# A change to a kernel

A Trainium2 kernel in Tile for eight cores. Each change is traced through the code before it is run; then its result is given, and at the end why.

## The inputs

From the reference program:

~~~python
kernel_name = 'mk_adaln_d2_jaxref_r8_d7e0b1'
~~~

The reference program's inputs, by name, type and shape, before any split over the cores:

~~~text
L0_attn_x: bfloat16 [1, 2048, 128]
L0_attn_W_q: bfloat16 [128, 128]
L0_attn_W_dkv: bfloat16 [128, 32]
L0_attn_W_uk: bfloat16 [32, 128]
L0_attn_W_uv: bfloat16 [32, 128]
L0_attn_W_o: bfloat16 [128, 128]
L0_attn_ln_gamma: bfloat16 [32]
L0_attn_ln_beta: bfloat16 [32]
L0_ffn_Wr: bfloat16 [8, 128]
L0_ffn_W1: bfloat16 [8, 128, 512]
L0_ffn_W2: bfloat16 [8, 512, 128]
L0_c: bfloat16 [1, 128]
L0_wmod: bfloat16 [128, 768]
L1_attn_Wq: bfloat16 [16, 8, 8]
L1_attn_Wk: bfloat16 [16, 8, 8]
L1_attn_Wv: bfloat16 [16, 8, 8]
L1_attn_Wo: bfloat16 [128, 128]
L1_ffn_gate_w: bfloat16 [8, 128]
L1_ffn_expert_gate: bfloat16 [8, 352, 128]
L1_ffn_expert_up: bfloat16 [8, 352, 128]
L1_ffn_expert_down: bfloat16 [8, 128, 352]
L1_ffn_shared_gate: bfloat16 [352, 128]
L1_ffn_shared_up: bfloat16 [352, 128]
L1_ffn_shared_down: bfloat16 [128, 352]
L1_c: bfloat16 [1, 128]
L1_wmod: bfloat16 [128, 768]
~~~

## The kernel

This version passes the check below. Parts that the changes do not touch are left out, as marked.

~~~python
import math
from contextlib import ExitStack, nullcontext
import numpy as np
import concourse.bass as bass
import concourse.tile as tile
from concourse import mybir
FP32 = mybir.dt.float32
FP16 = mybir.dt.float16
BF16 = mybir.dt.bfloat16
U32 = mybir.dt.uint32
I32 = mybir.dt.int32
AF = mybir.ActivationFunctionType
ALU = mybir.AluOpType
AX = mybir.AxisListType
T, D, H, HD, NC = 2048, 128, 16, 8, 8
Q = T // NC
EPS = 1e-5
GROUPS = [list(range(8))]
BIG = -30000.0
ALL = ("core_a", "core_b", "hbm")
def input_shard_spec():
    return {f"L1_ffn_expert_{n}": (ALL, None, None) for n in ("gate", "up", "down")}
def _tables():
    inv = (1.0 / 10000.0 ** (np.arange(4, dtype=np.float32) / np.float32(4))).astype(np.float32)
    s4 = 8.0 ** -0.25
    rope = np.zeros((NC, 128, 2, Q), np.float32)
    amask = np.zeros((NC, 128, 128), np.float16)
    col = np.zeros((NC, 128, 24), np.float32)
# ... lines 29 to 57 left out
    thr = np.tile(512.0 * np.arange(9, dtype=np.float32)[None], (128, 1))
    iota8 = np.tile(np.arange(8, dtype=np.float32)[None], (128, 1))
    tri = (np.arange(128)[:, None] < np.arange(128)[None, :]).astype(np.float32)
    misc = np.concatenate([bd, thr, iota8, tri, np.eye(128, dtype=np.float32)], axis=1)
    return rope, amask, col, bmask.reshape(128, 64), misc
def kernel(tc, ins, outs):
# ... lines 64 to 71 left out
    V, S, G, PE = nc.vector, nc.scalar, nc.gpsimd, nc.tensor
    pid = nc.sync.partition_id()
    with ExitStack() as st:
        wp = st.enter_context(tc.tile_pool(name="w", bufs=1))
        sp = st.enter_context(tc.tile_pool(name="s", bufs=2))
        def wt(shape, dt, name):
            return wp.tile(shape, dt, name=name)
# ... lines 79 to 91 left out
        misc = wt([128, 16 + 9 + 8 + 128 + 128], FP32, "misc")
        nc.scalar.dma_start(out=misc[:], in_=misc_d[:, :])
        bd, thr, iota8 = misc[:, 0:16], misc[:, 16:25], misc[:, 25:33]
        tri, idf = misc[:, 33:161], misc[:, 161:289]
# ... lines 96 to 99 left out
        lng = wt([32, 2], BF16, "lng")
# ... lines 101 to 104 left out
        col = wt([128, 24], FP32, "col")
        nc.sync.dma_start(out=col[:], in_=col_d[:, :, :][bass.ds(pid, 1)].rearrange("o p f -> (o p) f"))
        rope = wt([128, 2, Q], FP32, "rope")
        nc.sync.dma_start(out=rope[:], in_=rope_d[:, :, :, :][bass.ds(pid, 1)].rearrange("o p a f -> (o p) a f"))
        wq = wt([128, 128], BF16, "wq")
# ... lines 110 to 112 left out
        raw = {}
        for n in ("gate", "up"):
            ra = wt([128, 2, 2, 128], BF16, f"raw_{n}a")
            rb = wt([96, 2, 128], BF16, f"raw_{n}b")
            raw[n] = (ra, rb)
        rdn = wt([128, 2, 352], BF16, "raw_down")
        for j, pre in ((1, "expert"), (0, "shared")):
            for n in ("gate", "up", "down"):
                src = ins[f"L1_ffn_{pre}_{n}"]
                src = src[0] if j else src[:, :]
                if n == "down":
                    nc.sync.dma_start(out=rdn[:, j], in_=src)
                else:
                    nc.sync.dma_start(out=raw[n][0][:, j], in_=src[0:256, :].rearrange("(c p) d -> p c d", p=128))
                    nc.sync.dma_start(out=raw[n][1][:, j], in_=src[256:352, :])
        am = wt([128, 128], FP16, "am")
        nc.sync.dma_start(out=am[:], in_=amask_d[:, :, :][bass.ds(pid, 1)].rearrange("o p f -> (o p) f"))
        bm = wt([128, 2, 32], FP16, "bm")
        nc.sync.dma_start(out=bm[:], in_=bmask_d[:, :].rearrange("p (a b) -> p a b", a=2))
        id16 = wt([128, 128], FP16, "id16")
        nc.sync.dma_start(out=id16[:], in_=id16_d[:, :])
        wo = [wt([128, 128], BF16, f"wo{l}") for l in range(2)]
        nc.sync.dma_start(out=wo[0][:], in_=ins["L0_attn_W_o"][:, :])
        nc.sync.dma_start(out=wo[1][:], in_=ins["L1_attn_Wo"][:, :])
        wqkv1 = wt([128, 3, 8], BF16, "wqkv1")
        for j, n in enumerate("qkv"):
            nc.sync.dma_start(out=wqkv1[:, j], in_=ins[f"L1_attn_W{n}"][:, :, :].rearrange("h d e -> (h d) e"))
        rt = [wt([8, 128], BF16, f"rt{l}") for l in range(2)]
        nc.sync.dma_start(out=rt[0][:], in_=ins["L0_ffn_Wr"][:, :])
        nc.sync.dma_start(out=rt[1][:], in_=ins["L1_ffn_gate_w"][:, :])
        w1 = wt([128, 8, 512], BF16, "w1")
        w2 = wt([128, 8, 4, 128], BF16, "w2")
        def load_ffn0():
            V.tensor_copy(w1[0:1, 0, 0:1], kvf[0:1, 1, 0:1])
            V.tensor_copy(w1[0:1, 4, 0:1], kvf[0:1, 1, 0:1])
            for e in range(0, 8, 2):
                V.tensor_copy(w2[0:1, e, 0, 0:1], kvf[0:1, 1, 0:1])
            for hh in range(2):
                es = slice(4 * hh, 4 * hh + 4)
                nc.sync.dma_start(out=w1[:, es], in_=ins["L0_ffn_W1"][es].rearrange("e d f -> d e f"))
            for hh in range(4):
                es = slice(2 * hh, 2 * hh + 2)
                nc.sync.dma_start(out=w2[:, es], in_=ins["L0_ffn_W2"][es].rearrange("e (c p) d -> p e c d", p=128))
        econst = wt([128, 16], FP32, "econst")
        nhalf = wt([128, 2], FP32, "nhalf")
        G.memset(nhalf[:], -0.5)
        G.memset(econst[:], math.e)
        idb_t = wt([128, 128], BF16, "idb")
        idb = idb_t[:]
        okcnt = wt([1, 1], I32, "okcnt")
        junk = wt([128, 2], FP32, "junk")
        bq = wt([128, 128], FP16, "bq")
        ones32 = wt([128, 128], FP32, "ones32")
        m16 = [wt([128, 2, 128], FP16, f"m16_{i}") for i in range(4)]
        vv = wt([128, 16, 16, 9], BF16, "vv")
        pts = [wt([128, 16, 2, Q], BF16, f"pt{i}") for i in range(2)]
        def padded(src, name):
            dst = wt([src.shape[0], 2, 2, 8, 16], BF16, name)
            G.memset(dst[:], 0.0)
            sv = src[:].rearrange("p (f h d) -> p f h d", f=2, h=8)
            G.tensor_copy(dst[:, 0, :, :, 0:8], sv)
            G.tensor_copy(dst[:, 1, :, :, 0:4], sv[:, :, :, 4:8])
            G.tensor_copy(dst[:, 1, :, :, 4:8], sv[:, :, :, 0:4])
            return dst
        def fills():
            for i in range(4):
                G.memset(m16[i][:], 0.0)
            G.memset(vv[:, :, :, 8:9], 1.0)
            for i in range(2):
                for p in range(8):
                    lo = 128 * (p // 4)
                    if 32 * p > lo:
                        G.memset(pts[i][:, 2 * p : 2 * p + 2, :, lo : 32 * p], 0.0)
            G.memset(bq[:], 0.0)
            G.tensor_copy(bq[:, 0:16], bm[:, 0, 0:16])
            G.memset(ones32[:], 1.0)
        def silu_cols(l, pool):
            c32 = sp.tile([128, 4], FP32, name="c32")
            V.tensor_copy(c32[:, 0:1], cvec[:, l : l + 1])
            S.activation(c32[:, 1:2], c32[:, 0:1], AF.Exp, scale=-1.0)
            V.tensor_scalar(c32[:, 2:3], c32[:, 1:2], 1.0, None, ALU.add)
            V.reciprocal(c32[:, 3:4], c32[:, 2:3])
            cs = wt([128, 128], FP16, f"cs{l}")
            V.tensor_scalar(cs[:], c32[:, 0:1].to_broadcast([128, 128]), c32[:, 3:4], None, ALU.mult)
            mc = wt([128, 4], FP32, f"mc{l}")
            gr = wt([128, 2, 128], FP32, f"gr{l}")
            ps = pool.tile([128, 512], FP32, name="ps_m", tag="misc")
            for j, k in enumerate((0, 1, 3, 4)):
                PE.matmul(ps[:, j : j + 1], wmod[l][:, 128 * k : 128 * k + 128], cs[:, 0:1], start=True, stop=True)
            V.tensor_copy(mc[:], ps[:, 0:4])
            V.tensor_scalar(mc[:, 1:4:2], mc[:, 1:4:2], 1.0, None, ALU.add)
            return mc, lambda: gates(l, cs, gr, pool)
        def gates(l, cs, gr, pool):
            ps = pool.tile([128, 512], FP32, name="ps_g", tag="misc")
            for j, k in enumerate((2, 5)):
                PE.matmul(ps[:, 128 + 128 * j : 256 + 128 * j], cs[:], wmod[l][:, 128 * k : 128 * k + 128], start=True, stop=True)
            graw = sp.tile([128, 2, 128], FP32, name="graw")
            V.tensor_copy(graw[:], ps[:, 128:384].rearrange("p (a b) -> p a b", a=2))
            sg = sp.tile([128, 2, 128], FP32, name="sgn")
            V.tensor_scalar(sg[:], graw[:], 0.0, 2.0, ALU.is_ge, ALU.mult)
            ng = sp.tile([128, 2, 128], FP32, name="nabs")
            V.tensor_scalar(ng[:], graw[:], -1.0, None, ALU.mult)
            V.tensor_tensor(ng[:], ng[:], graw[:], ALU.max)
            V.tensor_scalar(ng[:], ng[:], 0.25, None, ALU.max)
            V.scalar_tensor_tensor(gr[:], sg[:], -1.0, ng[:], ALU.add, ALU.mult)
            woa = wt([128, 128], FP16, f"woa{l}")
            V.tensor_tensor(woa[:], wo[l][:], gr[:, 0], ALU.mult)
            return gr, woa
        def norm(src, name):
            n, f = src.shape[1], src.shape[2]
            bs = sp.tile([128, 2, 6], FP32, name="bs")
            mv = sp.tile([128, 2, 2], FP32, name="mv")
            for t in range(n):
                V.bn_stats(bs[:, t], src[:, t])
                V.bn_aggr(mv[:, t], bs[:, t])
            rs = sp.tile([128, 2], FP32, name="rs")
            G.tensor_scalar(rs[:], mv[:, :, 1], EPS, None, ALU.add)
            G.tensor_tensor(rs[:], rs[:], nhalf[:], ALU.pow)
            xn = sp.tile([128, n, f], FP32, name=name)
            for t in range(n):
                V.tensor_scalar(xn[:, t], src[:, t], mv[:, t, 0:1], rs[:, t : t + 1], ALU.subtract, ALU.mult)
            return xn
        def ht(xn, mc, j, pool, want32=False, tag1="misc", tag2="misc", hfirst=False, **kw):
            ps = [pool.tile([128, 512], FP32, name="ps_t0", tag=tag1, **(kw if tag1 == tag2 else {})), pool.tile([128, 512], FP32, name="ps_t1", tag=tag2, **kw)]
            h = sp.tile([128, Q], FP16, name="hT")
            h32 = sp.tile([128, Q], FP32, name="hT32") if want32 else None
            half = [slice(128 * t, 128 * t + 128) for t in range(2)]
            for t in range(2):
                PE.transpose(ps[t][:, 0:128], xn[:, t], idf)
            bias, scale = mc[:, j : j + 1], mc[:, j + 1 : j + 2]
            if hfirst:
                for out in (h, h32):
                    S.activation(out[:, half[0]], ps[0][:, 0:128], AF.Identity, bias=bias, scale=scale)
                    V.tensor_scalar(out[:, half[1]], ps[1][:, 0:128], scale, bias, ALU.mult, ALU.add)
            elif want32:
                for t in range(2):
                    S.activation(h[:, half[t]], ps[t][:, 0:128], AF.Identity, bias=bias, scale=scale)
                    V.tensor_scalar(h32[:, half[1 - t]], ps[1 - t][:, 0:128], scale, bias, ALU.mult, ALU.add)
            else:
                S.activation(h[:, half[0]], ps[0][:, 0:128], AF.Identity, bias=bias, scale=scale)
                V.tensor_scalar(h[:, half[1]], ps[1][:, 0:128], scale, bias, ALU.mult, ALU.add)
            return h, h32
        kv = wt([128, 3, 8, Q], FP16, "kv")
        kvf = kv[:].rearrange("p h r f -> p h (r f)")
        def perm(ap):
            return ap.rearrange("p (i b) -> p b i", b=16)
        def unp(ap):
            return ap.rearrange("p (b i) -> p b i", i=16)
        def gather(kmine, vmine):
            with tc.collective(replica_groups=GROUPS, shared_outs=[kv[:]], sems=3) as cc:
                srcs = (kmine[:, 0], vmine[:], kmine[:, 1])
                for sem, slot, src in zip(cc.sems, (0, 2, 1), srcs):
                    cc.remote_dma_broadcast_einops(kv[:, slot], src, remote_sem=sem, repeat="R p f -> S p R f")
                for sem, slot in zip(cc.sems, (0, 2, 1)):
                    cc.wait_inc(sem, 16, acquire=[kv[:, slot]])
        def heat(ps, n):
            for _ in range(n):
                PE.matmul(ps, idb, w1[:, 0, 0:256], start=True, stop=True, skip_group_check=True)
        def attention(qm, woa, xres, xname, sub=False, warm=None):
            with tc.tile_pool(name="ps_s", bufs=3, space=bass.MemoryType.PSUM) as pss, tc.tile_pool(
                name="ps_a", bufs=1, space=bass.MemoryType.PSUM
            ) as psa:
                acc = psa.tile([128, 2, 16, 9], FP32, name="acc")
                groups = [(f, i, sd) for f in range(2) for sd in range(2) for i in range(2)]
                qe = {}
                def fill(f, sd, unit, q_ap):
                    ps = pss.tile([128, 2, 512], FP32, name="S")
# ... lines 280 to 304 left out
                def run(*gens):
                    live = list(gens)
                    while live:
                        live = [x for x in live if next(x, 0) is None]
                mxa = {}
                def mfill(n, unit):
                    f, i, sd = groups[n]
                    return fill(f, sd, unit, qm[:, f, i])
                def efill(n, unit):
                    f, i, sd = groups[n]
                    return fill(f, sd, unit, qe[n])
                def mstep(n, unit, views, via_act):
                    for p, ps in zip(unit, views):
                        if p == 0:
                            mxa[n] = sp.tile([128, 2, 2, Q], FP16, name="mx")
                            S.activation(mxa[n][:], ps, AF.Copy)
                            continue
                        a = mxa[n][:, :, :, 32 * p : Q]
                        if via_act and p < 4:
                            cp = sp.tile([128, 2, 2, Q], FP16, name="mcp")
                            S.activation(cp[:, :, :, 32 * p : Q], ps, AF.Copy)
                            ps = cp[:, :, :, 32 * p : Q]
                        V.tensor_tensor(a, ps, a, ALU.max)
                mfs = {}
                def mf_a(n):
                    mfs[n] = mm = sp.tile([128, 2, Q], FP16, name="mm")
                    V.tensor_tensor(mm[:], mxa[n][:, :, 0], mxa[n][:, :, 1], ALU.max)
                def mf_b(n):
                    f, i, sd = groups[n]
                    mm = mfs[n]
                    tp = psa.tile([128, 2, 2, 128], FP16, name="tp")
                    for g in range(2):
                        for t in range(2):
                            PE.transpose(tp[:, t, g], mm[:, g, 128 * t : 128 * t + 128], id16[:])
                    V.tensor_reduce(
                        m16[2 * sd + i][:].rearrange("p t (g c) -> p t g c", g=4)[:, :, 2 * sd : 2 * sd + 2, 16 * i + 8], tp[:], AX.X, ALU.max, negate=True
                    )
                def mf_d(n):
                    f, i, sd = groups[n]
                    tq = psa.tile([128, 2, 2, 128], FP16, name="tp")
                    for t in range(2):
                        PE.transpose(tq[:, 0, t], m16[2 * sd + i][:, t], id16[:])
                    qe[n] = sp.tile([128, Q], FP16, name="qe", bufs=3)
                    V.tensor_tensor(qe[n][:].rearrange("p (t q) -> p t q", t=2), tq[:, 0], qm[:, f, i].rearrange("p (t q) -> p t q", t=2), ALU.add)
                def estep(n, unit, views):
                    pt = pts[n % 2]
                    for p, ps in zip(unit, views):
                        S.activation(pt[:, 2 * p : 2 * p + 2, :, 32 * p : Q].rearrange("p e g q -> p g e q"), ps, AF.Exp)
# ... lines 353 to 370 left out
                def load_vv():
                    for bq in range(2):
                        tp = pss.tile([128, 2, 512], FP32, name="S")[:].rearrange("p a b -> p (a b)").bitcast(FP16)
                        for bb in range(8):
                            b = 8 * bq + bb
                            PE.transpose(tp[:, 128 * bb : 128 * bb + 128], kvf[:, 2, bass.ds(b, 128, 16)], id16[:])
                        src = tp[:, 0:1024].rearrange("p (b h d) -> p b h d", b=8, h=16)
                        S.activation(vv[:, 8 * bq : 8 * bq + 8, :, 0:8], src, AF.Copy)
                def vv_piece(j):
                    tp = psa.tile([128, 2, 2, 128], FP16, name="tp")[:].rearrange("p a b c -> p (a b) c")
                    for bb in range(4):
                        PE.transpose(tp[:, bb], kvf[:, 2, bass.ds(4 * j + bb, 128, 16)], id16[:])
                    V.tensor_copy(vv[:, 4 * j : 4 * j + 4, :, 0:8], tp.rearrange("p b (h d) -> p b h d", h=16))
                def mfirst(*ns):
                    f, _, sd = groups[ns[0]]
                    ps = pss.tile([128, 2, 512], FP32, name="S")
# ... lines 387 to 431 left out
                    def quota(k, es):
                        done[es] = done.get(es, 0) + 1
                        return done[es] <= 2
# ... lines 435 to 457 left out
                with tc.manual_schedule():
                    hs = pss.tile([128, 2, 512], FP32, name="S")[:, 0, 0:256]
                    if sub:
                        okv = sp.tile([128, 2, 2, 16], FP32, name="okv")
                        V.tensor_scalar(okv[:, 0], acc[:, :, :, 8], 1e30, None, ALU.is_le)
                        V.tensor_scalar(okv[:, 1], acc[:, :, :, 8], 1e-25, None, ALU.is_ge)
                        okr = sp.tile([128, 1], FP32, name="okr")
                        V.tensor_reduce(okr[:], okv[:].rearrange("p a t h -> p (a t h)"), AX.X, ALU.min)
                        okp = psa.tile([128, 2, 2, 128], FP16, name="tp")[:].rearrange("p a b c -> p (a b c)").bitcast(FP32)
                        PE.matmul(okp[0:1, 0:1], okr[:], ones32[:, 0:1], start=True, stop=True)
                        V.tensor_copy(okcnt[:], okp[0:1, 0:1])
                    li = sp.tile([128, 2, 16], FP32, name="li")
                    V.reciprocal(li[:], acc[:, :, :, 8])
                    o = sp.tile([128, 2, 16, 8], FP16, name="o")
# ... lines 472 to 474 left out
                    tp = psa.tile([128, 2, 2, 128], FP16, name="tp")
                    for t in range(2):
                        PE.transpose(tp[:, 0, t], o[:, t].rearrange("p h d -> p (h d)"), id16[:])
                    ot = sp.tile([128, 2, 128], FP16, name="ot")
                    V.tensor_copy(ot[:], tp[:, 0])
                    heat(hs, 2)
                    ps = pss.tile([128, 2, 512], FP32, name="S")
# ... lines 482 to 485 left out
                return xo
        def mask_q(qr, qm):
            for i in range(2):
                V.tensor_scalar(qm[:, :, i], qr[:], col[:, i : i + 1], None, ALU.mult)
        def top2(lg, name, then=None):
            mx = sp.tile([128, 2, 8], FP32, name="t2v")
            ix = sp.tile([128, 2, 8], U32, name="t2i")
            for t in range(2):
                V.max(mx[:, t], lg[:, t])
            if then is not None:
                then(mx)
            for t in range(2):
                V.max_index(ix[:, t], mx[:, t], lg[:, t])
            ixf = sp.tile([128, 2, 8], FP32, name="t2f")
            V.tensor_copy(ixf[:], ix[:])
            oh = sp.tile([128, 2, 2, 8], FP32, name=name)
            V.tensor_tensor(
                oh[:],
                iota8.unsqueeze(1).unsqueeze(1).to_broadcast([128, 2, 2, 8]),
                ixf[:].rearrange("p t k -> p k t")[:, 0:2].unsqueeze(3).to_broadcast([128, 2, 2, 8]),
                ALU.is_equal,
            )
            return oh, mx
        def router_w(l, pool):
            r16 = sp.tile([8, 128], FP32, name="r32")
            V.tensor_copy(r16[:], rt[l][:])
            ps = pool.tile([128, 512], FP32, name="ps_r", tag="misc")
            PE.transpose(ps[:, 0:8], r16[:], idf[0:8, 0:8])
            rT = wt([128, 8], FP32, f"rT{l}")
            V.tensor_copy(rT[:], ps[:, 0:8])
            return rT
        wsh = wt([128, 3, 384], FP16, "wsh")
        wmy = wt([128, 3, 384], FP16, "wmy")
        wex = wt([128, 8, 3, 384], FP16, "wex")
        def expert_weights(pw):
            for dst in (wsh, wmy):
                G.memset(dst[:, 0:2, 352:384], 0.0)
                G.memset(dst[:, 2, 256:384], 0.0)
            for j, dst in ((1, wmy), (0, wsh)):
                for k, n in enumerate(("gate", "up")):
                    ra, rb = raw[n]
                    ps = pw.tile([128, 1024], BF16, name="wtp", tag="wtp")
                    for c in range(2):
                        PE.transpose(ps[:, 128 * c : 128 * c + 128], ra[:, j, c], idb)
                    PE.transpose(ps[:, 256:352], rb[:, j], idb[0:96, 0:96])
                    S.activation(dst[:, k, 0:352], ps[:, 0:352], AF.Copy)
                ps = pw.tile([128, 1024], BF16, name="wtp", tag="wtp")
                for c in range(3):
                    w = 128 if c < 2 else 96
                    PE.transpose(ps[0:w, 128 * c : 128 * c + 128], rdn[:, j, 128 * c : 128 * c + w], idb)
                V.tensor_tensor(
                    dst[:, 2, 0:256].rearrange("p (c d) -> p c d", c=2),
                    ps[:, 0:256].rearrange("p (c d) -> p c d", c=2),
                    gr1[:, 1].unsqueeze(1).to_broadcast([128, 2, 128]),
                    ALU.mult,
                )
                V.tensor_tensor(dst[0:96, 2, 256:384], ps[0:96, 256:384], gr1[0:96, 1], ALU.mult)
        with tc.tile_pool(name="ps0", bufs=2, space=bass.MemoryType.PSUM) as p0:
            xn = norm(x[:], "xn")
            wka = padded(wuk, "wka")
            mc0, rest0 = silu_cols(0, p0)
            h, _ = ht(xn, mc0, 0, p0)
            pl = p0.tile([128, 512], FP32, name="pl", tag="misc")
            for t in range(2):
                PE.matmul(pl[:, 32 * t : 32 * t + 32], h[:, 128 * t : 128 * t + 128], wdkv[:], start=True, stop=True)
            lat = sp.tile([128, 2, 32], FP32, name="lat")
            V.tensor_copy(lat[:], pl[:, 0:64].rearrange("p (t f) -> p t f", t=2))
            latn = norm(lat[:], "latn")
            plt = p0.tile([128, 512], FP32, name="plt", tag="misc")
            for t in range(2):
                PE.transpose(plt[0:32, 128 * t : 128 * t + 128], latn[:, t], idf)
            lng32 = sp.tile([32, 2], FP32, name="lng32")
            V.tensor_copy(lng32[:], lng[:])
            latT = sp.tile([32, Q], FP16, name="latT")
            V.tensor_scalar(latT[:], plt[0:32, 0:Q], lng32[:, 0:1], lng32[:, 1:2], ALU.mult, ALU.add)
            def rope_proj(wa, src, out, addc):
                t1 = sp.tile([128, 2, Q], FP32, name="rp1")
                t2 = sp.tile([128, 2, Q], FP32, name="rp2")
                for a, tt in ((0, t1), (1, t2)):
                    pk = p0.tile([128, 512], FP32, name="pk", tag="misc")
                    for f in range(2):
                        PE.matmul(
                            pk[:, Q * f : Q * f + Q], wa[:, a, f].rearrange("p h d -> p (h d)"), src[:], start=True, stop=True
                        )
                    V.tensor_tensor(
                        tt[:],
                        pk[:].rearrange("p (f q) -> p f q", f=2),
                        rope[:, a].unsqueeze(1).to_broadcast([128, 2, Q]),
                        ALU.mult,
                    )
                if addc is None:
                    V.tensor_tensor(out[:], t1[:], t2[:], ALU.add)
                else:
                    for f in range(2):
                        V.scalar_tensor_tensor(perm(out[:, f]), unp(t1[:, f]), addc, unp(t2[:, f]), ALU.add, ALU.add)
            kmine = wt([128, 2, Q], FP16, "kmine")
            rope_proj(wka, latT, kmine, col[:, 4:5])
            pv = p0.tile([128, 512], FP32, name="pv", tag="misc")
            PE.matmul(pv[:, 0:Q], wuv[:], latT[:], start=True, stop=True)
            vmine = wt([128, Q], FP16, "vmine")
            S.activation(perm(vmine[:]), unp(pv[:, 0:Q]), AF.Copy)
            gather(kmine, vmine)
            load_ffn0()
            qr = sp.tile([128, 2, Q], FP16, name="qr")
            wqa = padded(wq, "wqa")
            rope_proj(wqa, h, qr, None)
            qm = wt([128, 2, 2, Q], FP16, "qm")
            mask_q(qr, qm)
            fills()
            V.tensor_copy(idb_t[:], idf)
            mc1, rest1 = silu_cols(1, p0)
            gr1, woa1 = rest1()
            expert_weights(p0)
            gr0, woa0 = rest0()
            rT0 = router_w(0, p0)
            rT1 = router_w(1, p0)
        w2g = wt([128, 8, 4, 128], FP16, "w2g")
        wbd = wt([128, 3, 2, 8, 16], BF16, "wbd")
        G.memset(wbd[:], 0.0)
        for j in range(3):
            for f in range(2):
                G.tensor_tensor(
                    wbd[:, j, f, :, 0:8],
                    wqkv1[:, j].unsqueeze(1).to_broadcast([128, 8, 8]),
                    bd[:, 8 * f : 8 * f + 8].unsqueeze(2).to_broadcast([128, 8, 8]),
                    ALU.mult,
                )
        with tc.collective(replica_groups=GROUPS, shared_outs=[wex[:]], sems=1) as cc:
            cc.remote_dma_broadcast_einops(wex[:], wmy[:], remote_sem=cc.sems[0], repeat="R p k f -> S p R k f")
            cc.wait_inc(cc.sems[0], 16, acquire=[wex[:]])
        wvb = wt([128, 16, 8], BF16, "wvb")
        G.tensor_copy(wvb[:], wbd[:, 2, :, :, 0:8].rearrange("p f h d -> p (f h) d"))
        for e in range(8):
            G.tensor_tensor(w2g[:, e], w2[:, e], gr0[:, 1].unsqueeze(1).to_broadcast([128, 4, 128]), ALU.mult)
        x1 = attention(qm, woa0, x, "x1", warm=AF.Gelu)
        gT = {}
        with tc.tile_pool(name="ps1", bufs=1, space=bass.MemoryType.PSUM) as p1:
            oha = wt([128, 8, 2, 8], FP32, "oha")
            yps = [p1.tile([128, 2, 2, 128], FP32, name=f"yp{j}") for j in range(4)]
            hs = yps[3][:, 0].rearrange("p t d -> p (t d)")
            with tc.manual_schedule():
                xn = norm(x1[:], "xn")
                heat(hs, 14)
                h, h32 = ht(xn, mc0, 2, p1, want32=True, tag2="hp", bufs=3)
                heat(hs, 5)
            wgt = sp.tile([128, 2, 2], FP32, name="wgt")
            acts = {}
            def l0_up(e):
                acts[e] = sp.tile([128, 4, Q], BF16, name="act0", bufs=3)
                for cpair in range(2):
                    hp = p1.tile([128, 512], FP32, name="hp", bufs=3)
                    for c2 in range(2):
                        c = 2 * cpair + c2
                        PE.matmul(hp[:, Q * c2 : Q * c2 + Q], w1[:, e, 128 * c : 128 * c + 128], h[:], start=True, stop=True)
                    S.activation(acts[e][:, 2 * cpair : 2 * cpair + 2], hp[:].rearrange("p (c q) -> p c q", c=2), AF.Gelu)
            def l0_down(e):
                for t in range(2):
                    for c in range(4):
                        PE.matmul(
                            yps[e // 2][:, e % 2, t],
                            acts[e][:, c, 128 * t : 128 * t + 128],
                            w2g[:, e, c],
                            start=(e % 2 == 0 and t == 0 and c == 0),
                            stop=(c == 3),
                            skip_group_check=True,
                        )
            def route():
                lgp = p1.tile([128, 512], FP32, name="lgp", tag="misc")
                for t in range(2):
                    PE.matmul(lgp[:, 8 * t : 8 * t + 8], h32[:, 128 * t : 128 * t + 128], rT0[:], start=True, stop=True)
                lg = sp.tile([128, 2, 8], FP32, name="lg")
                V.tensor_copy(lg[:], lgp[:, 0:16].rearrange("p (t e) -> p t e", t=2))
                oh, mx = top2(lg, "oh0")
                ohs = sp.tile([128, 2, 8], FP32, name="ohs")
                V.tensor_tensor(ohs[:], oh[:, 0], oh[:, 1], ALU.add)
                with tc.collective(replica_groups=GROUPS, shared_outs=[oha[:]], sems=1) as cc:
                    cc.remote_dma_broadcast_einops(
                        oha[:].rearrange("p r t e -> p r (t e)"),
                        ohs[:].rearrange("p t e -> p (t e)"),
                        remote_sem=cc.sems[0],
                        repeat="R p f -> S p R f",
                    )
                    cc.wait_inc(cc.sems[0], 16, acquire=[oha[:]])
                dv = sp.tile([128, 2], FP32, name="dv")
                V.tensor_tensor(dv[:], mx[:, :, 1], mx[:, :, 0], ALU.subtract)
                G.tensor_tensor(dv[:], econst[:, 0:2], dv[:], ALU.pow)
                ds1 = sp.tile([128, 2], FP32, name="ds1")
                V.tensor_scalar(ds1[:], dv[:], 1.0, None, ALU.add)
                V.reciprocal(wgt[:, 0], ds1[:])
                V.tensor_tensor(wgt[:, 1], wgt[:, 0], dv[:], ALU.mult)
                return oh
            def positions(oh):
                tot = sp.tile([128, 2, 8], FP32, name="tot")
                V.tensor_reduce(tot[:], oha[:].rearrange("p r t e -> p t e r"), AX.X, ALU.add)
                les = sp.tile([128, 8, 2, 8], FP32, name="les")
# ... lines 681 to 686 left out
                lsum = sp.tile([128, 2, 8], FP32, name="lsum")
                V.tensor_reduce(lsum[:], les[:].rearrange("p r t e -> p t e r"), AX.X, ALU.add)
                rk = p1.tile([128, 512], FP32, name="rk", tag="misc")
# ... lines 690 to 692 left out
                cn = sp.tile([128, 8, 2], FP32, name="cn")
                V.tensor_copy(cn[:], rk[:, 32:48].rearrange("p (t e) -> p e t", t=2))
                rp = sp.tile([128, 2, 8], FP32, name="rp")
                V.tensor_tensor(rp[:], rk[:, 0:16].rearrange("p (t e) -> p t e", t=2), lsum[:], ALU.add)
                sc = sp.tile([128, 8, 2], FP32, name="scn")
# ... lines 698 to 701 left out
                pm = sp.tile([128, 2, 2, 8], FP32, name="pm")
                V.tensor_tensor(pm[:], rp[:].unsqueeze(1).to_broadcast([128, 2, 2, 8]), oh[:], ALU.mult)
                pos = sp.tile([128, 4], FP32, name="pos")
                V.tensor_reduce(pos[:], pm[:].rearrange("p k t e -> p (k t) e"), AX.X, ALU.add)
                ge = sp.tile([128, 4, 9], FP32, name="ge")
# ... lines 707 to 709 left out
                dd = sp.tile([128, 2, 2, 8], FP32, name="dd")
# ... lines 711 to 713 left out
                cw = sp.tile([128, 2, 8], FP32, name="cw")
# ... lines 715 to 717 left out
            def l0_add(j, cw):
                for e in (2 * j, 2 * j + 1):
                    for t in range(2):
                        V.scalar_tensor_tensor(
                            x2[:, t], yps[j][:, e % 2, t], cw[:, t, e : e + 1], (x1 if e == 0 else x2)[:, t], ALU.mult, ALU.add
                        )
# ... lines 724 to 739 left out
        with tc.tile_pool(name="ps2", bufs=2, space=bass.MemoryType.PSUM) as p2:
            xn = norm(x2[:], "xn")
            h, _ = ht(xn, mc1, 0, p2)
            pk = p2.tile([128, 512], FP32, name="pk1", tag="misc")
# ... lines 744 to 747 left out
            pv = p2.tile([128, 512], FP32, name="pv1", tag="misc")
# ... lines 749 to 751 left out
            pq = p2.tile([128, 512], FP32, name="pq1", tag="misc")
            for f in range(2):
                PE.matmul(pq[:, Q * f : Q * f + Q], wbd[:, 0, f].rearrange("p h d -> p (h d)"), h[:], start=True, stop=True)
            qr = sp.tile([128, 2, Q], FP16, name="qr")
# ... lines 756 to 758 left out
        def tail(sub, xname):
            x3 = attention(qm, woa1, x2, xname, sub=sub, warm=AF.Silu)
            with tc.tile_pool(name="ps3", bufs=1, space=bass.MemoryType.PSUM) as p3:
                with tc.manual_schedule():
                    hs = p3.tile([128, 6, Q], FP32, name="gu", bufs=2)[:, 0]
# ... lines 764 to 767 left out
                lg = sp.tile([128, 2, 8], FP32, name="lg")
                cw = sp.tile([128, 2, 9], FP32, name="cw1")
                ex = sp.tile([128, 2, 8], FP32, name="ex")
                yacc = [None, None]
                acts, ups, sgs = {}, {}, {}
                def weights(e):
                    return wsh[:] if e == 0 else wex[:, e - 1]
                def l1_gate(e):
                    w = weights(e)
                    sgs[e] = sp.tile([128, 3, Q], BF16, name="sg1")
                    gu = p3.tile([128, 6, Q], FP32, name="gu", bufs=2)
                    gp, ups[e] = gu[:, 0:3], gu[:, 3:6]
                    up = ups[e]
                    for k, dst in ((0, gp), (1, up)):
                        for c in range(3):
                            PE.matmul(dst[:, c], w[:, k, 128 * c : 128 * c + 128], h[:], start=True, stop=True, skip_group_check=True)
                    S.activation(sgs[e][:], gp, AF.Silu)
                def l1_mul(e):
                    acts[e] = sp.tile([128, 3, Q], BF16, name="act1", bufs=4)
                    V.tensor_tensor(acts[e][:], ups[e], sgs[e][:], ALU.mult)
                yps = {}
                def l1_down(e):
                    w = weights(e)
                    yps[e] = [p3.tile([128, 512], FP32, name="yp1", bufs=2)[:, 0:128] for _ in range(2)]
                    for t in range(2):
                        for c in range(3):
                            PE.matmul(
# ... lines 795 to 798 left out
                                stop=(c == 2),
                                skip_group_check=True,
                            )
                def l1_add(e):
                    for t in range(2):
                        ny = fin[:, t] if e == 8 else sp.tile([128, 128], FP32, name=f"ya{t}")[:]
                        if e == 0:
                            V.tensor_tensor(ny, yps[e][t], x3[:, t], ALU.add)
                        elif t == 1 and e < 7:
                            sc = sp.tile([128, 128], FP32, name="ysc")
                            S.activation(sc[:], yps[e][t], AF.Copy, scale=cw[:, t, e : e + 1])
                            G.tensor_tensor(ny, sc[:], yacc[t], ALU.add)
                        else:
                            V.scalar_tensor_tensor(ny, yps[e][t], cw[:, t, e : e + 1], yacc[t], ALU.mult, ALU.add)
                        yacc[t] = ny
                def logits():
                    lgp = p3.tile([128, 512], FP32, name="lgp", tag="yp1", bufs=2)
                    for t in range(2):
                        PE.matmul(lgp[:, 8 * t : 8 * t + 8], h32[:, 128 * t : 128 * t + 128], rT1[:], start=True, stop=True)
                    return lgp
                def route_a(lgp):
                    V.tensor_copy(lg[:], lgp[:, 0:16].rearrange("p (t e) -> p t e", t=2))
                    th = sp.tile([128, 2, 8], FP32, name="th")
                    def exps(mx):
                        V.tensor_tensor(ex[:], lg[:], mx[:, :, 0:1].to_broadcast([128, 2, 8]), ALU.subtract)
                        S.activation(th[:], ex[:], AF.Tanh, scale=0.5)
                    oh, _ = top2(lg, "oh1", exps)
                    V.tensor_tensor(oh[:, 0], oh[:, 0], oh[:, 1], ALU.add)
                    return oh, th
                def route_b(oh, th):
                    num = sp.tile([128, 2, 8], FP32, name="num")
                    V.tensor_scalar(num[:], th[:], 1.0, None, ALU.add)
                    V.tensor_scalar(th[:], th[:], -1.0, 1.0, ALU.mult, ALU.add)
                    V.reciprocal(th[:], th[:])
                    V.tensor_tensor(ex[:], num[:], th[:], ALU.mult)
                    sm = sp.tile([128, 2], FP32, name="sm")
                    V.tensor_tensor(num[:], oh[:, 0], ex[:], ALU.mult)
                    V.tensor_reduce(sm[:], ex[:], AX.X, ALU.add)
                    tw = sp.tile([128, 2], FP32, name="tw")
                    V.tensor_reduce(tw[:], num[:], AX.X, ALU.add)
                    V.scalar_tensor_tensor(tw[:], sm[:], 1e-20, tw[:], ALU.mult, ALU.add)
                    V.reciprocal(tw[:], tw[:])
                    V.tensor_tensor(cw[:, :, 1:9], num[:], tw[:].unsqueeze(2).to_broadcast([128, 2, 8]), ALU.mult)
# ... lines 842 to 870 left out
~~~

## The check

Each version is built for the chip and then run in the instruction-level simulator with its race detector on. The run must end, and the outputs must be finite and agree with the reference within bounds. A version can fail by a data race, a semaphore race, a deadlock, NaN or inf, wrong values, a read of memory that it has not written, or a refusal by the build. The simulator fills memory that was never written with NaN and refuses most reads of bytes that still belong to an earlier tile. Tile gives a tile its slot at its first write; tiles of one tag take their slots in the order in which the code first writes them, while other ready work may be reordered; a deadlock over slots is found when the kernel is built.

## Change 1, to the kernel above

~~~diff
--- before.py
+++ after.py
@@ -137,16 +137,16 @@
         wqkv1 = wt([128, 3, 8], BF16, "wqkv1")
         for j, n in enumerate("qkv"):
             nc.sync.dma_start(out=wqkv1[:, j], in_=ins[f"L1_attn_W{n}"][:, :, :].rearrange("h d e -> (h d) e"))
-        rt = [wt([8, 128], BF16, f"rt{l}") for l in range(2)]
-        nc.sync.dma_start(out=rt[0][:], in_=ins["L0_ffn_Wr"][:, :])
-        nc.sync.dma_start(out=rt[1][:], in_=ins["L1_ffn_gate_w"][:, :])
+        rt = wt([128, 2, 8], BF16, "rt")
+        nc.sync.dma_start(out=rt[:, 0], in_=ins["L0_ffn_Wr"][:, :].rearrange("e d -> d e"))
+        nc.sync.dma_start(out=rt[:, 1], in_=ins["L1_ffn_gate_w"][:, :].rearrange("e d -> d e"))
         w1 = wt([128, 8, 512], BF16, "w1")
         w2 = wt([128, 8, 4, 128], BF16, "w2")
         def load_ffn0():
-            V.tensor_copy(w1[0:1, 0, 0:1], kvf[0:1, 1, 0:1])
-            V.tensor_copy(w1[0:1, 4, 0:1], kvf[0:1, 1, 0:1])
+            G.tensor_copy(w1[0:1, 0, 0:1], kvf[0:1, 1, 0:1])
+            G.tensor_copy(w1[0:1, 4, 0:1], kvf[0:1, 1, 0:1])
             for e in range(0, 8, 2):
-                V.tensor_copy(w2[0:1, e, 0, 0:1], kvf[0:1, 1, 0:1])
+                G.tensor_copy(w2[0:1, e, 0, 0:1], kvf[0:1, 1, 0:1])
             for hh in range(2):
                 es = slice(4 * hh, 4 * hh + 4)
                 nc.sync.dma_start(out=w1[:, es], in_=ins["L0_ffn_W1"][es].rearrange("e d f -> d e f"))
@@ -174,51 +174,60 @@
             G.tensor_copy(dst[:, 1, :, :, 0:4], sv[:, :, :, 4:8])
             G.tensor_copy(dst[:, 1, :, :, 4:8], sv[:, :, :, 0:4])
             return dst
-        def fills():
+        def fills_a():
             for i in range(4):
                 G.memset(m16[i][:], 0.0)
+            G.memset(bq[:], 0.0)
+            G.memset(ones32[:], 1.0)
+        def fills_b():
+            G.tensor_copy(bq[:, 0:16], bm[:, 0, 0:16])
             G.memset(vv[:, :, :, 8:9], 1.0)
             for i in range(2):
                 for p in range(8):
                     lo = 128 * (p // 4)
                     if 32 * p > lo:
                         G.memset(pts[i][:, 2 * p : 2 * p + 2, :, lo : 32 * p], 0.0)
-            G.memset(bq[:], 0.0)
-            G.tensor_copy(bq[:, 0:16], bm[:, 0, 0:16])
-            G.memset(ones32[:], 1.0)
-        def silu_cols(l, pool):
-            c32 = sp.tile([128, 4], FP32, name="c32")
+        def silu_a(l):
+            c32 = sp.tile([128, 4], FP32, name=f"c32{l}")
             V.tensor_copy(c32[:, 0:1], cvec[:, l : l + 1])
             S.activation(c32[:, 1:2], c32[:, 0:1], AF.Exp, scale=-1.0)
+            return c32
+        def silu_b(l, c32):
             V.tensor_scalar(c32[:, 2:3], c32[:, 1:2], 1.0, None, ALU.add)
             V.reciprocal(c32[:, 3:4], c32[:, 2:3])
             cs = wt([128, 128], FP16, f"cs{l}")
             V.tensor_scalar(cs[:], c32[:, 0:1].to_broadcast([128, 128]), c32[:, 3:4], None, ALU.mult)
-            mc = wt([128, 4], FP32, f"mc{l}")
-            gr = wt([128, 2, 128], FP32, f"gr{l}")
+            return cs
+        def mods_mm(l, cs, pool):
             ps = pool.tile([128, 512], FP32, name="ps_m", tag="misc")
             for j, k in enumerate((0, 1, 3, 4)):
                 PE.matmul(ps[:, j : j + 1], wmod[l][:, 128 * k : 128 * k + 128], cs[:, 0:1], start=True, stop=True)
+            return ps
+        def mods(l, ps):
+            mc = wt([128, 4], FP32, f"mc{l}")
             V.tensor_copy(mc[:], ps[:, 0:4])
             V.tensor_scalar(mc[:, 1:4:2], mc[:, 1:4:2], 1.0, None, ALU.add)
-            return mc, lambda: gates(l, cs, gr, pool)
-        def gates(l, cs, gr, pool):
+            return mc
+        def gates_mm(l, cs, pool):
             ps = pool.tile([128, 512], FP32, name="ps_g", tag="misc")
             for j, k in enumerate((2, 5)):
                 PE.matmul(ps[:, 128 + 128 * j : 256 + 128 * j], cs[:], wmod[l][:, 128 * k : 128 * k + 128], start=True, stop=True)
-            graw = sp.tile([128, 2, 128], FP32, name="graw")
-            V.tensor_copy(graw[:], ps[:, 128:384].rearrange("p (a b) -> p a b", a=2))
+            graw = wt([128, 2, 128], FP32, f"graw{l}")
+            S.activation(graw[:], ps[:, 128:384].rearrange("p (a b) -> p a b", a=2), AF.Copy)
+            return graw
+        def gates(l, graw):
+            gr = wt([128, 2, 128], FP32, f"gr{l}")
             sg = sp.tile([128, 2, 128], FP32, name="sgn")
-            V.tensor_scalar(sg[:], graw[:], 0.0, 2.0, ALU.is_ge, ALU.mult)
+            G.tensor_scalar(sg[:], graw[:], 0.0, 2.0, ALU.is_ge, ALU.mult)
+            G.tensor_scalar(sg[:], sg[:], -1.0, None, ALU.add)
             ng = sp.tile([128, 2, 128], FP32, name="nabs")
-            V.tensor_scalar(ng[:], graw[:], -1.0, None, ALU.mult)
-            V.tensor_tensor(ng[:], ng[:], graw[:], ALU.max)
-            V.tensor_scalar(ng[:], ng[:], 0.25, None, ALU.max)
-            V.scalar_tensor_tensor(gr[:], sg[:], -1.0, ng[:], ALU.add, ALU.mult)
+            G.tensor_tensor(ng[:], sg[:], graw[:], ALU.mult)
+            G.tensor_scalar(ng[:], ng[:], 0.25, None, ALU.max)
+            G.tensor_tensor(gr[:], sg[:], ng[:], ALU.mult)
             woa = wt([128, 128], FP16, f"woa{l}")
-            V.tensor_tensor(woa[:], wo[l][:], gr[:, 0], ALU.mult)
+            G.tensor_tensor(woa[:], wo[l][:], gr[:, 0], ALU.mult)
             return gr, woa
-        def norm(src, name):
+        def norm(src, name, mid=None):
             n, f = src.shape[1], src.shape[2]
             bs = sp.tile([128, 2, 6], FP32, name="bs")
             mv = sp.tile([128, 2, 2], FP32, name="mv")
@@ -228,6 +237,8 @@
             rs = sp.tile([128, 2], FP32, name="rs")
             G.tensor_scalar(rs[:], mv[:, :, 1], EPS, None, ALU.add)
             G.tensor_tensor(rs[:], rs[:], nhalf[:], ALU.pow)
+            if mid is not None:
+                mid()
             xn = sp.tile([128, n, f], FP32, name=name)
             for t in range(n):
                 V.tensor_scalar(xn[:, t], src[:, t], mv[:, t, 0:1], rs[:, t : t + 1], ALU.subtract, ALU.mult)
@@ -506,100 +517,96 @@
                 ALU.is_equal,
             )
             return oh, mx
-        def router_w(l, pool):
-            r16 = sp.tile([8, 128], FP32, name="r32")
-            V.tensor_copy(r16[:], rt[l][:])
-            ps = pool.tile([128, 512], FP32, name="ps_r", tag="misc")
-            PE.transpose(ps[:, 0:8], r16[:], idf[0:8, 0:8])
-            rT = wt([128, 8], FP32, f"rT{l}")
-            V.tensor_copy(rT[:], ps[:, 0:8])
-            return rT
         wsh = wt([128, 3, 384], FP16, "wsh")
         wmy = wt([128, 3, 384], FP16, "wmy")
         wex = wt([128, 8, 3, 384], FP16, "wex")
-        def expert_weights(pw):
-            for dst in (wsh, wmy):
-                G.memset(dst[:, 0:2, 352:384], 0.0)
-                G.memset(dst[:, 2, 256:384], 0.0)
-            for j, dst in ((1, wmy), (0, wsh)):
-                for k, n in enumerate(("gate", "up")):
-                    ra, rb = raw[n]
-                    ps = pw.tile([128, 1024], BF16, name="wtp", tag="wtp")
-                    for c in range(2):
-                        PE.transpose(ps[:, 128 * c : 128 * c + 128], ra[:, j, c], idb)
-                    PE.transpose(ps[:, 256:352], rb[:, j], idb[0:96, 0:96])
-                    S.activation(dst[:, k, 0:352], ps[:, 0:352], AF.Copy)
+        def expert_weights(pw, j, dst):
+            for k, n in enumerate(("gate", "up")):
+                ra, rb = raw[n]
                 ps = pw.tile([128, 1024], BF16, name="wtp", tag="wtp")
-                for c in range(3):
-                    w = 128 if c < 2 else 96
-                    PE.transpose(ps[0:w, 128 * c : 128 * c + 128], rdn[:, j, 128 * c : 128 * c + w], idb)
-                V.tensor_tensor(
-                    dst[:, 2, 0:256].rearrange("p (c d) -> p c d", c=2),
-                    ps[:, 0:256].rearrange("p (c d) -> p c d", c=2),
-                    gr1[:, 1].unsqueeze(1).to_broadcast([128, 2, 128]),
-                    ALU.mult,
-                )
-                V.tensor_tensor(dst[0:96, 2, 256:384], ps[0:96, 256:384], gr1[0:96, 1], ALU.mult)
-        with tc.tile_pool(name="ps0", bufs=2, space=bass.MemoryType.PSUM) as p0:
-            xn = norm(x[:], "xn")
+                for c in range(2):
+                    PE.transpose(ps[:, 128 * c : 128 * c + 128], ra[:, j, c], idb)
+                PE.transpose(ps[:, 256:352], rb[:, j], idb[0:96, 0:96])
+                S.activation(dst[:, k, 0:352], ps[:, 0:352], AF.Copy)
+            ps = pw.tile([128, 1024], BF16, name="wtp", tag="wtp")
+            for c in range(3):
+                w = 128 if c < 2 else 96
+                PE.transpose(ps[0:w, 128 * c : 128 * c + 128], rdn[:, j, 128 * c : 128 * c + w], idb)
+            S.activation(dst[:, 2, 0:256], ps[:, 0:256], AF.Copy)
+            S.activation(dst[0:96, 2, 256:384], ps[0:96, 256:384], AF.Copy)
+        def expert_gate(dst, gr):
+            for c in range(3):
+                w = 128 if c < 2 else 96
+                v = dst[0:w, 2, 128 * c : 128 * c + 128]
+                G.tensor_tensor(v, v, gr[0:w, 1], ALU.mult)
+        with tc.tile_pool(name="ps0", bufs=2, space=bass.MemoryType.PSUM) as p0, tc.manual_schedule():
+            fills_a()
+            c32 = [silu_a(0)]
+            V.tensor_copy(idb_t[:], idf)
+            css, psm = [], []
+            def mid():
+                css.append(silu_b(0, c32[0]))
+                psm.append(mods_mm(0, css[0], p0))
+                c32.append(silu_a(1))
+            xn = norm(x[:], "xn", mid)
+            mc0 = mods(0, psm[0])
             wka = padded(wuk, "wka")
-            mc0, rest0 = silu_cols(0, p0)
             h, _ = ht(xn, mc0, 0, p0)
             pl = p0.tile([128, 512], FP32, name="pl", tag="misc")
             for t in range(2):
                 PE.matmul(pl[:, 32 * t : 32 * t + 32], h[:, 128 * t : 128 * t + 128], wdkv[:], start=True, stop=True)
             lat = sp.tile([128, 2, 32], FP32, name="lat")
             V.tensor_copy(lat[:], pl[:, 0:64].rearrange("p (t f) -> p t f", t=2))
-            latn = norm(lat[:], "latn")
+            lng32 = sp.tile([32, 2], FP32, name="lng32")
+            def mid2():
+                V.tensor_copy(lng32[:], lng[:])
+                css.append(silu_b(1, c32[1]))
+            latn = norm(lat[:], "latn", mid2)
+            wqa = padded(wq, "wqa")
             plt = p0.tile([128, 512], FP32, name="plt", tag="misc")
             for t in range(2):
                 PE.transpose(plt[0:32, 128 * t : 128 * t + 128], latn[:, t], idf)
-            lng32 = sp.tile([32, 2], FP32, name="lng32")
-            V.tensor_copy(lng32[:], lng[:])
             latT = sp.tile([32, Q], FP16, name="latT")
             V.tensor_scalar(latT[:], plt[0:32, 0:Q], lng32[:, 0:1], lng32[:, 1:2], ALU.mult, ALU.add)
-            def rope_proj(wa, src, out, addc):
+            expert_weights(p0, 1, wmy)
+            def rope_proj(wa, src, f, out, addc):
+                pk = p0.tile([128, 512], FP32, name="pk", tag="misc")
+                for a in range(2):
+                    PE.matmul(pk[:, Q * a : Q * a + Q], wa[:, a, f].rearrange("p h d -> p (h d)"), src[:], start=True, stop=True)
                 t1 = sp.tile([128, 2, Q], FP32, name="rp1")
-                t2 = sp.tile([128, 2, Q], FP32, name="rp2")
-                for a, tt in ((0, t1), (1, t2)):
-                    pk = p0.tile([128, 512], FP32, name="pk", tag="misc")
-                    for f in range(2):
-                        PE.matmul(
-                            pk[:, Q * f : Q * f + Q], wa[:, a, f].rearrange("p h d -> p (h d)"), src[:], start=True, stop=True
-                        )
-                    V.tensor_tensor(
-                        tt[:],
-                        pk[:].rearrange("p (f q) -> p f q", f=2),
-                        rope[:, a].unsqueeze(1).to_broadcast([128, 2, Q]),
-                        ALU.mult,
-                    )
+                V.tensor_tensor(t1[:], pk[:].rearrange("p (a q) -> p a q", a=2), rope[:], ALU.mult)
                 if addc is None:
-                    V.tensor_tensor(out[:], t1[:], t2[:], ALU.add)
+                    V.tensor_tensor(out, t1[:, 0], t1[:, 1], ALU.add)
                 else:
-                    for f in range(2):
-                        V.scalar_tensor_tensor(perm(out[:, f]), unp(t1[:, f]), addc, unp(t2[:, f]), ALU.add, ALU.add)
+                    V.scalar_tensor_tensor(perm(out), unp(t1[:, 0]), addc, unp(t1[:, 1]), ALU.add, ALU.add)
             kmine = wt([128, 2, Q], FP16, "kmine")
-            rope_proj(wka, latT, kmine, col[:, 4:5])
+            vmine = wt([128, Q], FP16, "vmine")
+            rope_proj(wka, latT, 0, kmine[:, 0], col[:, 4:5])
             pv = p0.tile([128, 512], FP32, name="pv", tag="misc")
             PE.matmul(pv[:, 0:Q], wuv[:], latT[:], start=True, stop=True)
-            vmine = wt([128, Q], FP16, "vmine")
             S.activation(perm(vmine[:]), unp(pv[:, 0:Q]), AF.Copy)
+            rope_proj(wka, latT, 1, kmine[:, 1], col[:, 4:5])
             gather(kmine, vmine)
-            load_ffn0()
             qr = sp.tile([128, 2, Q], FP16, name="qr")
-            wqa = padded(wq, "wqa")
-            rope_proj(wqa, h, qr, None)
             qm = wt([128, 2, 2, Q], FP16, "qm")
-            mask_q(qr, qm)
-            fills()
-            V.tensor_copy(idb_t[:], idf)
-            mc1, rest1 = silu_cols(1, p0)
-            gr1, woa1 = rest1()
-            expert_weights(p0)
-            gr0, woa0 = rest0()
-            rT0 = router_w(0, p0)
-            rT1 = router_w(1, p0)
+            for f in range(2):
+                rope_proj(wqa, h, f, qr[:, f], None)
+                for i in range(2):
+                    V.tensor_scalar(qm[:, f, i], qr[:, f], col[:, i : i + 1], None, ALU.mult)
+            expert_weights(p0, 0, wsh)
+            psm.append(mods_mm(1, css[1], p0))
+            graw1 = gates_mm(1, css[1], p0)
+            graw0 = gates_mm(0, css[0], p0)
+            mc1 = mods(1, psm[1])
+            fills_b()
+            gr1, woa1 = gates(1, graw1)
+            expert_gate(wmy, gr1)
+            expert_gate(wsh, gr1)
+            gr0, woa0 = gates(0, graw0)
         w2g = wt([128, 8, 4, 128], FP16, "w2g")
+        rT = wt([128, 2, 8], FP32, "rT")
+        G.tensor_copy(rT[:], rt[:])
+        rT0, rT1 = rT[:, 0], rT[:, 1]
         wbd = wt([128, 3, 2, 8, 16], BF16, "wbd")
         G.memset(wbd[:], 0.0)
         for j in range(3):
@@ -613,6 +620,7 @@
         with tc.collective(replica_groups=GROUPS, shared_outs=[wex[:]], sems=1) as cc:
             cc.remote_dma_broadcast_einops(wex[:], wmy[:], remote_sem=cc.sems[0], repeat="R p k f -> S p R k f")
             cc.wait_inc(cc.sems[0], 16, acquire=[wex[:]])
+        load_ffn0()
         wvb = wt([128, 16, 8], BF16, "wvb")
         G.tensor_copy(wvb[:], wbd[:, 2, :, :, 0:8].rearrange("p f h d -> p (f h) d"))
         for e in range(8):
@@ -652,7 +660,7 @@
             def route():
                 lgp = p1.tile([128, 512], FP32, name="lgp", tag="misc")
                 for t in range(2):
-                    PE.matmul(lgp[:, 8 * t : 8 * t + 8], h32[:, 128 * t : 128 * t + 128], rT0[:], start=True, stop=True)
+                    PE.matmul(lgp[:, 8 * t : 8 * t + 8], h32[:, 128 * t : 128 * t + 128], rT0, start=True, stop=True)
                 lg = sp.tile([128, 2, 8], FP32, name="lg")
                 V.tensor_copy(lg[:], lgp[:, 0:16].rearrange("p (t e) -> p t e", t=2))
                 oh, mx = top2(lg, "oh0")
@@ -814,7 +822,7 @@
                 def logits():
                     lgp = p3.tile([128, 512], FP32, name="lgp", tag="yp1", bufs=2)
                     for t in range(2):
-                        PE.matmul(lgp[:, 8 * t : 8 * t + 8], h32[:, 128 * t : 128 * t + 128], rT1[:], start=True, stop=True)
+                        PE.matmul(lgp[:, 8 * t : 8 * t + 8], h32[:, 128 * t : 128 * t + 128], rT1, start=True, stop=True)
                     return lgp
                 def route_a(lgp):
                     V.tensor_copy(lg[:], lgp[:, 0:16].rearrange("p (t e) -> p t e", t=2))
~~~

### Trace

1. Hunks in the diff's order.
 - Router weights: `rt` becomes one [128, 2, 8] BF16 tile, loaded by two transposing access patterns.
 - `load_ffn0`: its poke copies move from V to G, and its call moves after the `wex` collective.
 - `fills` splits into `fills_a` (`m16`, `bq`, `ones32`) and `fills_b` (`bq` block, `vv`, `pts`).
 - `silu_cols` splits into `silu_a`, `silu_b`, `mods_mm`, `mods`; `gates` splits into `gates_mm` (PE, S) and `gates` (G).
 - `norm` gains `mid`.
 - `router_w` is removed.
 - `expert_weights` loses its gate multiply and its two memsets; `expert_gate` is added.
 - The `ps0` block runs under `tc.manual_schedule()`, and `rope_proj` works per `f`.
 - `rT` is filled by G after `ps0`; the two logit matmuls use `rT0` and `rT1` as access patterns.

2. Router weights. Is `rT0` the same matrix as before? Formerly an [8, 128] tile was transposed by PE into [128, 8]. Now the DMA writes `rt[d, 0, e]` from `Wr[e, d]`, and `G.tensor_copy(rT[:], rt[:])` casts SBUF to SBUF. Both give row d, column e. The DMA's last dimension is strided, which the Trainium skill's DMA page describes as one descriptor per element: 1024 data elements for 128 by 8, far under the limit of 65,535 per engine. It is slow but legal. `rT0 = rT[:, 0]` is [128, 8], so the matmul shape is unchanged.

3. `load_ffn0` on G. `G.tensor_copy(w1[0:1, 0, 0:1], kvf[0:1, 1, 0:1])` reads SBUF only, so GpSimd may do it. It depends on slot 1 of `kv`, written by the first gather, whose call precedes it. The later DMAs overwrite whole halves of `w1` and quarters of `w2`, covering the poked elements. The readers, `w2g` on G and `heat` in attention, come after the call in code. No reader of `w1` or `w2` stands between the old and new call sites in the printed lines.

4. Fills. `bq` is zeroed in `fills_a` and its columns 0:16 are written in `fills_b`, both on G in that order, with Tile tracking the overlap. `m16`, `ones32`, `vv` column 8 and `pts` are written before attention as before. Nothing from the old `fills` is lost.

5. Gates arithmetic. For graw = -0.1: is_ge gives 0, times 2 is 0, minus 1 is -1; ng = 0.1, then max 0.25; gr = -0.25. The old code gave (0 - 1) * max(0.1, 0.25) = -0.25. For graw = 0.5: sg = 1, ng = 0.5, gr = 0.5, equal again. PSUM is read by `S.activation(graw[:], ps[...])`, and every G operand is in SBUF, so the rule that GpSimd cannot touch PSUM holds.

6. Slots of tag "misc" (two banks) under manual order. `ps_m` for layer 0 is read in `mods(0, psm[0])`, which precedes `ht`, so `ps_t0` and `ps_t1` find both slots. `pl` and `plt` each have their readers ahead of the next need. `pk`, `pv`, `pk` and then the query `pk` pair each have their reader issued right after. The tight place is the end: `mods_mm(1)` holds one slot until `mods(1, psm[1])`, which comes after `gates_mm(1)` and `gates_mm(0)`. Could the third tile be stuck? The `gates_mm(1)` tile has its only reader, the S copy to `graw1`, before `gates_mm(0)` writes, so one slot is returned; slots come from a free pool. Even a wait on `ps_m` would be met by a V copy that does not depend on `gates_mm(0)`. No deadlock is established. Tag "wtp" has each tile read by S before the third is taken.

7. `mid` callbacks. In the first norm, `silu_b(0, ...)` needs `c32` column 1, written by S in `silu_a(0)`. `mods_mm` follows it, then `silu_a(1)` under its own name `c321`. In `mid2`, `silu_b(1, c32[1])` and the `lng32` copy precede their readers. `mods_mm(1, css[1], p0)` comes later. No cycle appears between V, S, G and PE here.

8. `rope_proj`. For fixed f, `pk` holds a = 0 at columns 0:256 and a = 1 at 256:512. Multiplying by `rope[:]`, [128, 2, Q], pairs the same a, and the sum of `t1[:, 0]` and `t1[:, 1]` equals the old `t1[:, f] + t2[:, f]`. `kmine[:, 0]` and `kmine[:, 1]` are both written before `gather`; `qm[:, f, i]` is written for all four pairs.

9. Expert weights. Which bytes of `wmy` and `wsh` are written now? For k = 0 and 1: `dst[:, k, 0:352]`. For slot 2: `dst[:, 2, 0:256]` on 128 partitions and `dst[0:96, 2, 256:384]`. The removed lines were `G.memset(dst[:, 0:2, 352:384], 0.0)` and `G.memset(dst[:, 2, 256:384], 0.0)`. Do the replacements cover columns 352:384 of slots 0 and 1, and partitions 96:128 of slot 2 columns 256:384? `fills_a` and `fills_b` write only `m16`, `bq`, `ones32`, `vv` and `pts`. `expert_gate` touches `dst[0:w, 2, ...]` with w = 96 at c = 2, so it neither reads nor writes the gap. Both tiles are created by `wt` just above, each with its own name in a pool of one buffer, and the printed code from there to the collective has no other write.

10. Who reads the gap? First the collective: `cc.remote_dma_broadcast_einops(wex[:], wmy[:], ...)` sends all of `wmy`, the never-written columns included, to all eight cores. Then `l1_gate`, with c = 2, loads `w[:, k, 256:384]` from `wsh` for e = 0 and from `wex` for e = 1 to 8. Columns 352:384 become output partitions 96:128 of chunk 2, so the bad values enter `gp` and `up`, then Silu and the product `acts`. `l1_down` is partly left out; its reading of partitions 96:128 is not needed for the finding, since the broadcast and the gate matmul are printed. These bytes are filled with NaN by the simulator.

11. Weighing. The missing zero fill is certain on every schedule and on every core, met first at the `wex` broadcast, well before the L1 matmuls. The slot question of step 6 is only possible. The forecast is therefore a failure through a read of memory never written, namely the padding of `wmy`; if the check reports only its consequence, it would show as NaN.

Verdict before the run: it reads memory that it has not written, or goes out of bounds (chance of passing: 4 in 100).

### Result

The version read memory that it had not written, or went out of bounds.

~~~text
concourse.bass_interp.WorkerFailure: Worker process crashed during simulation: 4 (exit code 1)
Worker 4 raised RuntimeError: Attempt to read data for sbuf tensor wmy_180 (id: 48) accessed memory that's partially uninitialized
~~~

## Trying a fix

Step 9 of the trace found this fault. The tensor `wmy_180` is the tile `wmy`, which the `wex` broadcast sends whole: columns 352:384 of slots 0 and 1, and partitions 96:128 of slot 2's columns 256:384, are never written. `wsh` has the same gap, so both need their zeros back.

~~~diff
--- before.py
+++ after.py
@@ -180,4 +180,7 @@
             G.memset(bq[:], 0.0)
             G.memset(ones32[:], 1.0)
+            for dst in (wsh, wmy):
+                G.memset(dst[:, 0:2, 352:384], 0.0)
+                G.memset(dst[:, 2, 256:384], 0.0)
         def fills_b():
             G.tensor_copy(bq[:, 0:16], bm[:, 0, 0:16])
~~~

The four memsets run in `fills_a`, before `expert_weights` writes 0:352 and the 96 rows of slot 2, so every byte of `wmy` and `wsh` is written and the real weights land last. `wsh` and `wmy` exist by the time `fills_a()` is called. No space is added. The remaining risk is a second fault that the early stop hid: the strided router loads, or values. The build already succeeded, which speaks against a slot deadlock. Chance of passing: 85 in 100.

The patched version passed the check.

The run confirms that zeroing the padding of `wmy` and `wsh` removes the uninitialized read and that nothing in the simulator fails behind it; the patched version was not run on a chip. The patch cures the fault and keeps the other parts of the change. What it gives up is small: the slot 2 memsets also cover partitions 0:96, so the S copies of those bytes must follow them, as the V multiplies had to in the kernel before the change.

## Why change 1 failed

The deciding rule, that memory must be written before it is read, comes from the check and the message. Before the change, the two G memsets at the head of `expert_weights` protected both tiles; what the transposes then left unwritten held zeros, which add nothing to the expert sums. The message names the tile and not the reader, but the broadcast is the only printed read of `wmy` that reaches the unwritten bytes: `expert_gate` stops at row 96 for the third chunk.

A chip could be harmed. `l1_gate` multiplies by `w[:, k, 128 * c : 128 * c + 128]`, so leftover bytes reach partitions 96:128 of chunk 2 of `acts`. Whether `l1_down` contracts over them stands in left-out lines.

The trace in hindsight. The forecast was right. Step 9 decided it, by listing the written ranges against the removed memsets; step 10 then named the broadcast as first reader, and kept its finding clear of the left-out lines of `l1_down`. Step 3's list of readers is incomplete: `l0_up` also reads `w1`, after the call too. Step 6 left the slots of `ps_m` and the two `ps_g` tiles at "No deadlock is established". The patched version keeps that order, builds and runs, so the doubt is settled for the check. The gate arithmetic, the per-`f` rope and the moved `load_ffn0` also stand in the patched version.

To carry over. When a rewrite of a weight-packing function removes memsets, list the ranges that the remaining writers cover and compare them with the widest later read, here a broadcast of the whole padded tile.
